# A change to a kernel

A Trainium2 kernel in raw Bass. Each change is traced through the code before it is run; then its result is given, and at the end why.

## The inputs

The reference program's inputs, by name, type and shape:

~~~text
x: float32 [4, 1024, 1024]
ctx_1024: float32 [4, 1024, 512]
L0_attn_w_qkv: float32 [1024, 3072]
L0_attn_w_out: float32 [1024, 1024]
L0_xattn_Wq: float32 [128, 512]
L0_xattn_bq: float32 [128]
L0_xattn_Wk: float32 [128, 512]
L0_xattn_bk: float32 [128]
L0_ffn_select_weight: float32 [8, 1024, 8]
L0_ffn_select_mean_diff: float32 [8, 1024]
L0_ffn_imp_center: float32 [8]
L0_ffn_imp_slope: float32 [8]
L0_ffn_lora_update: float32 [8, 1024, 8]
L0_ffn_lora_degen: float32 [8, 1024, 8]
L0_ffn_bias_w: float32 [8, 1024]
L0_ffn_debias_w: float32 [8, 1024]
~~~

## The kernel

This version passes the check below. Parts that the changes do not touch are left out, as marked.

~~~python
from contextlib import ExitStack
import concourse.bass as bass
from concourse import mybir
F32 = mybir.dt.float32
F32R = mybir.dt.float32r
BF16 = mybir.dt.bfloat16
F16 = mybir.dt.float16
I32 = mybir.dt.int32
ALU = mybir.AluOpType
ACT = mybir.ActivationFunctionType
AX_X = mybir.AxisListType.X
P = 128
BATCH, SEQ, DM = 4, 1024, 1024
HEADS, HD = 16, 64
PAIRS = HEADS // 2
TB = SEQ // P
KC = DM // P
CTX, CD = 512, 128
CC = CTX // P
CQ = SEQ // 4
EXPERTS, SEL, LOW = 8, 8, 8
FW = EXPERTS * SEL + EXPERTS * LOW + EXPERTS
GK = EXPERTS * LOW + EXPERTS
GR = GK + 1
HALF = 512
EPS = 1e-5
PARTS = 4
UP_X, UP_A = 2.0 ** 10, 2.0 ** 14
NORM = 2.0 ** -24
Q_OUT = 2.0 ** -17
O_OUT = 2.0 ** -14
MASKED = -2.0 ** 110
LEAST = 2.0 ** -40
PE_BODY = """
# ... lines 35 to 37 left out
DVE_BODY = """
# ... lines 39 to 41 left out
ACT_BODY = """
# ... lines 43 to 45 left out
POOL_BODY = """
    WH2+ H00 H01 H10 H11 H20 H21 H30 H31 H40 H41 H50 H51 WH0++ H60 H61 WH1++ H70 H71
"""
SP_BODY = """
    WD2+ T0 WS0+ T1 WS1+ T2 WS2+ T3 T4 WD0++ T5 T6 WD1++ T7 V+
"""
PE_TAIL = """
    S2 S3 M1- S4 G0 S5 G1 M0 S6 G2 B00 S7 G3 B01 B10 B11 M1 B20 N0 B21 N1 B30 N2 B31 N3 B40 N4 B41 N5 B50 N6 B51 N7
    B60 B61 B70 B71 Z00 Z01 Z10 Z11 Z20 Z21 Z30 F0 Z31 Z40 F1 D0 Z41 Z50 F2 D1 U0 Z51 Z60 F3 D2 U1 Z61 Z70 F4 D3 U2
    Z71 F5 D4 U3 P000+ P001+ P002+ P003+ P010+ P011+ P012+ P013+ F6 D5 U4 P100+ P101+ P102+ P103+ P110+ P111+
    P112+ P113+ F7 D6 U5 P200+ P201+ P202+ P203+ P210+ P211+ P212+ P213+ D7 U6 S0+ S1+ U7
"""
DVE_TAIL = """
    L70- L71- CL21 R0 X1 L00 L01 X2 R1 L10 L11 R2 X3 KL JL0 R3 OL1- X4 L20 L21 QL0 JL1 R4 L30 L31 X5 L40
    L41 QL1 JL2 R5 OL0 X6 L50 L51 R6 QL2 JL3 X7 L60 L61 R7 QL3 RA0 L70 L71 RA1 LB0 OL1 CX0 LL0 LB1 CR0 RA2 CX1 CLO0
    LB2 CR1 CX2 LL1 CLO1 CR2 RA3 CX3 CLO2 LB3 CR3 CX4 CLO3 CR4 RA4 CX5 CLO4 LB4 CR5 CX6 CLO5 CR6 RA5 CX7 CLO6 LB5
    CR7 CLO7 RA6 LB6 AB0+ AB1+ AL0+ RA7 LB7 AL1+
    AB2+ XB0 TB0 LL2 AL2+ AB3+ TL0 LL3 XB1 TB1 AL3+ AB4+ TL1 LL4 XB2 TB2 GA0 AL4+ AB5+ GB0 TL2 LL5 XB3 TB3 GA1
    WLO0 AL5+ AB6+ GB1 TL3 LL6 XB4 TB4 GA2 WLO1 Y0 AL6+ AB7+ GB2 TL4 LL7 XB5 TB5 GA3 WLO2 Y1 AL7+ GB3 TL5 XB6 TB6
    GA4 WLO3 Y2 GB4 TL6 XB7 TB7 GA5 WLO4 Y3 GB5 TL7 CL00+ CL01+ GA6 WLO5 Y4 GB6 CL10+ CL11+ GA7 WLO6 Y5 GB7 CL20+
    CL21+ WLO7 Y6 X0+ Y7
"""
ACT_TAIL = """
    E00 E01 CH21 E10 E11 E20 E21 KH JH0 E30 E31 OH1- QH0 JH1 E40 E41 E50 E51 QH1 JH2 OH0 E60 E61 QH2 JH3 E70 E71
    QH3 LX0 OH1 CE0 LX1 CE1 CE2 CE3 LX2 CE4 CE5 CE6 CE7 AX0+ AX1+ AX2+ TX0 LX3 AX3+ TX1
    LX4 AX4+ TX2 GE0 LX5 AX5+ TX3 GE1 WHI0 LX6 AX6+ TX4 GE2 WHI1 LX7 AX7+ TX5 GE3 WHI2 TX6 GE4 WHI3 TX7 GE5 WHI4
    CH00+ CH01+ GE6 WHI5 CH10+ CH11+ GE7 WHI6 CH20+ WHI7 CH21+
"""
POOL_TAIL = """
    H00 H01 H10 H11 H20 H21 H30 H31 H40 H41 H50 H51 H60 H61 H70 H71 LS0 LH0 CHI0 LS1 CHI1 LH1 LS2 CHI2 CHI3 LS3
    CHI4 CHI5 LS4 CHI6 LS5 CHI7 LS6 AS0+ AS1+ AH0+ LS7
    AH1+ AS2+ LH2 AH2+ TS0 AS3+ TH0 LH3 AH3+ TS1 AS4+ TH1 LH4 AH4+ TS2 AS5+ TH2 LH5 AH5+ TS3 AS6+ TH3 LH6
    AH6+ TS4 AS7+ TH4 LH7 AH7+ TS5 TH5 TS6 TH6 TS7 TH7
"""
SP_TAIL = """
    OI0 OI1 T0 T1 OI2 T2 OI3 JI2 T3 T4 JI3 T5 RI0 T6 RI1 T7 WD0+ WD1+ WD2+ RI2 RI3 CT0 LT0 CT1 RI4
    LT1 RI5 CT2 CT3 RI6 CT4 CT5 RI7 CT6 CT7 AI0+ AI1+ AI2+ AT0+ AT1+ AI3+ LT2 AT2+
    TT0 AI4+ LT3 AT3+ TT1 AI5+ LT4 AT4+ AI6+ TT2 LT5 AT5+ AI7+ TT3 LT6 YO0 AT6+ TT4 LT7 YO1 AT7+ TT5
    YO2 TT6 YO3 TT7 YO4 WD0++ YO5 WD1++ YO6 V+ YO7
"""
PE_START = """
    WC+ P000+ P001+ P002+ P003+ P100+ P101+ P102+ P103+ P200+ P201+ P202+ P203+ CS SC0 P010+ P011+ P012+ P013+
    P110+ P111+ P112+ P113+ WC++ P210+ P211+ P212+ P213+ S0+ S1+
"""
DVE_START = """
# ... lines 91 to 93 left out
ACT_START = """
    AX0+ AX1+ AX2+ WN0+ AX3+ WN1+ AX4+ WN2+ AX5+ AX6+ AX7+ CH00+ CH10+ CH20+ CH01+ WN0++ WN1++ CH11+ WN2++ CH21+ WI0+++ WI1+++
"""
POOL_START = """
    AS0+ AS1+ AH0+ AS2+ AH1+ AS3+ AH2+ AS4+ AH3+ WH0+ AS5+ AH4+ WH1+ AS6+ AH5+ WH2+ AS7+ AH6+ AH7+ CF WH0++ WH1++
"""
SP_START = """
# ... lines 101 to 103 left out
ONCE = {
# ... lines 105 to 128 left out
def steps(text):
    order = []
    for word in text.split():
        name = word.rstrip("+-")
        kind = name.rstrip("0123456789")
        order.append((kind, tuple(int(c) for c in name[len(kind):]), word.count("+") - word.count("-")))
    return order
def decoder_layer(nc, x, w_qkv, w_out, ctx_t, w_ctx, b_ctx, w_ffn, v_ffn, w_up, center, slope, out):
    es = ExitStack()
    with es:
        def sem(name):
            return es.enter_context(nc.semaphore(name))
        def sems(names):
            return [sem(n) for n in names.split()]
        def sb(stack, name, shape, dt=F32):
            return stack.enter_context(nc.sbuf_tensor(name, shape, dt))
# ... lines 145 to 156 left out
        neg_half, bias_c = sizes[:, 101:102], sizes[:, 102:104]
# ... lines 158 to 169 left out
        xt, wo = r1, r1
        o16 = r2[:, :].rearrange("p (t s k q) -> p t s k q", t=TB, s=2, k=KC)
        x1 = r2[:, :].bitcast(F32).rearrange("p (t d) -> p t d", t=TB)
        pt = r3[:, :]
# ... lines 174 to 183 left out
        vn = sb(es, "vn", [P, 2, 2, TB, P], F16)
# ... lines 185 to 189 left out
        pn = sb(es, "pn", [P, 2, 4 * SEQ], F16)
# ... lines 191 to 204 left out
        with ExitStack() as s2:
            wc_raw = sb(s2, "wc_raw", [P, 2, CC, CD])
            wc_hi = sb(s2, "wc_hi", [P, 2, CC, CD], F32R)
            wc_lo = sb(s2, "wc_lo", [P, 2, CC, CD], F32R)
        w16 = sb(es, "w16", [P, 3, 2, KC, P], F16)
        with ExitStack() as s3:
            qk_hi = sb(s3, "qk_hi", [P, 2, SEQ], F32R)
            qk_lo = sb(s3, "qk_lo", [P, 2, SEQ], F32R)
        with ExitStack() as s4:
            ffn_raw = sb(s4, "ffn_raw", [P, KC, FW])
            vec_raw = sb(s4, "vec_raw", [P, KC, 2 * EXPERTS])
            ffn_prod = sb(s4, "ffn_prod", [P, KC, FW])
            up_raw = sb(s4, "up_raw", [GK, DM])
            ones = sb(s4, "ones", [P, P])
        xn3 = sb(es, "xn3", [P, 2, DM])
        t3 = sb(es, "t3", [P, 2, 2, KC, P], F16)
        wo_raw = xn3[:, 0, :]
        wo16 = t3[:, :, :, :, :].rearrange("p i s k t -> p i s (k t)")
        wo_scan = [xn3[:, 0, :]] + [
            t3[:, i, :, :, :].rearrange("p s k t -> p (s k t)").bitcast(F32) for i in range(2)]
        w_pairs = nc.dram_tensor("w_pairs", (3 * PAIRS, P, 2 * KC * P), F16).ap()
        wo_pairs = nc.dram_tensor("wo_pairs", (P, 2, KC, DM), F16).ap()
        ps_s = es.enter_context(nc.psum_tensor("ps_s", [P, 2, DM], F32))
        ps_p = es.enter_context(nc.psum_tensor("ps_p", [P, 2, HALF], F32))
        ps_o = es.enter_context(nc.psum_tensor("ps_o", [P, 2, HALF], F32))
        set_in, set_cst, set_prod, set_mm, set_free, set_split, set_hi = sems(
            "set_in set_cst set_prod set_mm set_free set_split set_hi")
        scan_in = [sem(f"scan_in{s}") for s in range(3)]
        scan_ok, own_ok, own_turn, own_step, own_up, grp_part, grp_turn, grp_step, grp_ok, up_o_ok = sems(
            "scan_ok own_ok own_turn own_step own_up grp_part grp_turn grp_step grp_ok up_o_ok")
        w_in = [sem(f"w_in{s}") for s in range(3)]
        wo_in = sem("wo_in")
        wh_ok, w_ok, woh_ok, wo_ok, wo_ld = sems("wh_ok w_ok woh_ok wo_ok wo_ld")
        w_st = [sem(f"w_st{t}") for t in range(3)]
        w_ld = [sem(f"w_ld{t}") for t in range(3)]
        wo_st = [sem(f"wo_st{s}") for s in range(2)]
        part_ok, ch_ok, c_ok, v_in = sems("part_ok ch_ok c_ok v_in")
        s_ok, peak_ok, low_ok, e_ok, den_ok, r_ok, h_ok, l_ok = sems(
            "s_ok peak_ok low_ok e_ok den_ok r_ok h_ok l_ok")
        t_in = [sem(f"t_in{s}") for s in range(2)]
        m_ok, oh_ok, o_ok = sems("m_ok oh_ok o_ok")
# ... lines 246 to 258 left out
        f_mm, f_read, f_step, f_z, f_e, f_w, f_g, f_x, l_turn, lt_ok, ll_ok, u_mm, y_ok, y_out = sems(
            "f_mm f_read f_step f_z f_e f_w f_g f_x l_turn lt_ok ll_ok u_mm y_ok y_out")
# ... lines 261 to 266 left out
        OF_PAIR = set("WI WN WC WD WS WH WL P CH CL V S X E H L T R M OH OL".split())
        def walk(engine, attend, rest):
# ... lines 269 to 273 left out
            for n in range(BATCH * PAIRS):
                b, p = divmod(n, PAIRS)
                for kind, args, off in (tails if p == PAIRS - 1 else bodies)[engine]:
# ... lines 277 to 284 left out
                    if off == 0:
                        for once, which, back_by in steps(ONCE.get((engine, n, kind + "".join(map(str, args))), "")):
                            rest(once, which, b + back_by)
        def rows(j):
            return slice(HD * j, HD * j + HD)
        def half(h):
            return slice(h * HALF, (h + 1) * HALF)
        def block_of(t):
            return slice(t * P, (t + 1) * P)
        def scores(q):
            base = HALF * (q % 2) if q < PARTS else 0
            return slice(base, base + (q + 1) * P)
        def turn_of(n, t, h):
            return 6 * n + (3 * h + t if n == 0 else 2 * t + h)
        def proj_bank(n, t, h):
            return ps_s[:, 0, half(turn_of(n, t, h) % 2)] if n % PAIRS == 0 else ps_p[:, h, :]
        def raw(n, t):
            if n == 0 or n == 1 and t == 2:
                return first_raw[:, 3 if n else t, :]
            return w_raw[:, t, :] if t < 2 else xn3[:, 1, :]
        def x_in(T):
            return x1[:, T, :] if T < TB else c_probs[:, T % 2, :]
        def junk(n):
            return pt[:, 8 * SEQ:9 * SEQ].rearrange("p (t d) -> p t d", t=TB) if n < 2 else o16[:, :, 0, PAIRS - 1, :]
        def sum_of(n, t):
            c = 8 * t + n if n < 4 or t < 2 else 32 + n - 4
            return squares[:, c:c + 1]
        def scan_sum(e):
            c = 24 + e if e < 8 else 12 + e
            return squares[:, c:c + 1]
        def scale(n, t):
            return up_w[:, 3 * n + t:3 * n + t + 1]
        def sc(n):
            return back[:, n % PAIRS:n % PAIRS + 1]
        def ctx_bank(t):
            return ps_o[:, 1, t * CQ:(t + 1) * CQ]
        def out_bank(i):
            return ps_p[:, :, :].rearrange("p h d -> p (h d)") if i < 2 else ps_s[:, i % 2, :]
        def norm3(i):
            return xn3[:, i % 3, :] if i % 3 < 2 else w_raw[:, 1, :]
        def qk_part(n, t, s, cols):
            return qk16[n % 2][:, (2 * t + s) * SEQ + cols.start:(2 * t + s) * SEQ + cols.stop]
        def pn_part(q, j, s, width):
            at0 = (2 * j + s) * width
            return pn[:, q % 2, at0:at0 + width]
        def probs_part(q, j, width):
            return probs[q % 2][:, j * SEQ:j * SEQ + width]
        def room(q):
            g, i = divmod(q, PARTS)
            return (28 * i, 28) if g else (76 + 12 * i, 12)
        def turned(q):
            at0 = room(q)[0] * P
            return pt[:, at0:at0 + 4 * (q + 1) * P].rearrange("p (a q) -> p a q", q=P)
        def keys_of(g, j, s, kb):
            q, a = max(kb, PARTS * g), 2 * j + s
            at0, step = room(q)
            return bass.AP(pt.tensor, pt.offset + (at0 + a * (q + 1) + kb) * P,
                           [pt.ap[0], [(step + a) * P, PARTS * g + PARTS - q], [1, P]])
        def heads_out(g, s, p):
            return o16[:, PARTS * g:PARTS * g + PARTS, s, p, :]
        def heads_bank(g):
            return ps_o[:, g, :].rearrange("p (t q) -> p t q", q=P)
        with nc.Block() as block:
            @block.sync
            def _(sp):
                def attend(kind, a, n):
# ... lines 351 to 355 left out
                    elif kind == "WS":
                        t, = a
                        if n < PAIRS:
                            sp.wait_ge(w_ok, 3 * n + t + 1)
                            sp.dma_start(w_pairs[3 * n + t], w16[:, t, :, :, :].rearrange("p s c d -> p (s c d)")
                                         ).then_inc(w_st[t], 16)
# ... lines 362 to 370 left out
                            sp.wait_ge(part_ok, 6 * (n - 1) + 2 * t + 2)
                        sp.dma_start(w16[:, t, :, :, :].rearrange("p s c d -> p (s c d)"), w_pairs[3 * (n % PAIRS) + t]
                                     ).then_inc(w_ld[t], 16)
                    elif kind == "T":
                        q, = a
                        sp.wait_ge(l_ok, 2 * (TB * n + q) + 2)
                        if q >= PARTS + 2:
                            sp.wait_ge(m_ok, 2 * n + 1)
                        elif q < PARTS and n > 0:
                            sp.wait_ge(m_ok, 2 * n)
                            if n % PAIRS == 0:
                                sp.wait_ge(xm_ok, n)
                        sp.dma_start_transpose(turned(q), pn[:, q % 2, 0:4 * (q + 1) * P]).then_inc(t_in[q % 2], 16)
                    elif kind == "V":
                        sp.wait_ge(c_ok, 6 * n + 6)
                        if n >= 2:
                            sp.wait_ge(m_ok, 2 * n - 2)
                        sp.dma_start_transpose(vn[:, n % 2, :, :, :].rearrange("p s k d -> p (s k) d"),
                                               vt16[:, :, :].rearrange("p s d -> p (s d)")).then_inc(v_in, 16)
                def constants():
                    sp.dma_start(ffn_raw[:, :, :], w_ffn.rearrange("(k p) c -> p k c", p=P)).then_inc(set_in, 16)
                    sp.dma_start(vec_raw[:, :, :], v_ffn.rearrange("(k p) c -> p k c", p=P)).then_inc(set_in, 16)
                    sp.dma_start(up_raw[:, :], w_up).then_inc(set_in, 16)
                    sp.dma_start(center_b[:, :], center.broadcast_to([P, EXPERTS])).then_inc(set_in, 16)
                    sp.dma_start(slope_b[:, :], slope.broadcast_to([P, EXPERTS])).then_inc(set_in, 16)
                    sp.dma_start(bias_c[:, :], b_ctx).then_inc(set_in, 16)
                def rest(kind, a, b):
                    if kind == "SI":
# ... lines 399 to 408 left out
                    T = TB * b + i
# ... lines 410 to 423 left out
                    elif kind == "VI":
                        if i == 0:
                            sp.wait_ge(scan_ok, 12)
                        else:
                            sp.wait_ge(wo_ok, i)
                        sp.dma_start(wo_raw, w_out[i]).then_inc(wo_in, 16)
                    elif kind == "VS":
                        sp.wait_ge(wo_ok, i + 1)
                        sp.dma_start(wo_pairs[:, :, i, :], wo16[:, i % 2, :, :]).then_inc(wo_st[i % 2], 16)
                    elif kind == "OI":
                        sp.wait_ge(part_ok, 6 * PAIRS * (b + 1))
                        if b == 0:
                            for s in range(2):
                                sp.wait_ge(wo_st[s], 64)
                        sp.dma_start(wo[:, :, 2 * i:2 * i + 2, :].rearrange("p s k d -> p s (k d)"),
                                     wo_pairs[:, :, 2 * i:2 * i + 2, :].rearrange("p s k d -> p s (k d)")
                                     ).then_inc(wo_ld, 16)
                    elif kind == "KI":
                        sp.wait_ge(part_ok, 6 * PAIRS * (b + 1) - 4)
                        sp.dma_start(wc_raw[:, :, :, :], w_ctx).then_inc(k_in, 16)
                    elif kind == "JI":
                        if i >= 2:
                            sp.wait_ge(j_ok, 4 * b + i - 1)
                        elif b == 0:
                            sp.wait_ge(w_ok, 3 * PAIRS)
                        else:
                            sp.wait_ge(y_ok, TB * b)
                        sp.dma_start(ctx_raw[:, i % 2, :, :], ctx_t[b, :, :, i * CQ:(i + 1) * CQ]).then_inc(j_in[i % 2], 16)
                    elif kind == "RI":
                        if i >= 2:
# ... lines 454 to 457 left out
                    elif kind == "CT":
                        sp.wait_ge(n_lo, T + 1)
                        sp.wait_ge(m_ok, 2 * PAIRS * (b + 1))
                        sp.dma_start_transpose(at[:, :, :, :].rearrange("p s k q -> p (s k) q")[:, :, block_of(i)],
                                               cn[:, i % 2, :, :].rearrange("p s d -> p (s d)")
# ... lines 463 to 482 left out
            def _(pe):
                def three(ps, lhs, rhs, ks, start=True, stop=True):
                    for k in ks:
                        (lh, ll), (rh, rl) = lhs(k), rhs(k)
                        pe.matmul(ps, lh, rh, start=start and k == ks[0], stop=False)
                        pe.matmul(ps, lh, rl, start=False, stop=False)
                        mm = pe.matmul(ps, ll, rh, start=False, stop=stop and k == ks[-1])
                    return mm
                def attend(kind, a, n):
# ... lines 492 to 530 left out
                    elif kind == "S":
# ... lines 532 to 549 left out
                        for j in range(2):
                            mm = pe.matmul(ps_s[:, j, to.stop - P:to.stop], ident_bf[:, :], mask_bf[:, :],
                                           start=False, stop=True, skip_group_check=True)
                        mm.then_inc(s_ok, 1)
                    elif kind == "M":
                        g, = a
                        for s in range(2):
                            pe.wait_ge(t_in[s], 16 * (4 * n + 2 * g + 2))
                        pe.wait_ge(v_in, 16 * (n + 1))
                        if n > 0:
# ... lines 560 to 563 left out
                            pe.wait_ge(own_up, n + 3)
                        if n == 2 and g == 1:
                            pe.wait_ge(grp_ok, 2)
                        if p == PAIRS - 1 and g == 1:
                            pe.wait_ge(ql_ok, 8 * b + 8)
                        for kb in range(PARTS * g + PARTS):
                            c = max(kb - PARTS * g, 0) * P
                            for vs, s in ((0, 0), (0, 1), (1, 0)):
                                for j in range(2):
                                    mm = pe.matmul(ps_o[rows(j), g, c:HALF], vn[:, n % 2, vs, kb, rows(j)],
                                                   keys_of(g, j, s, kb), start=kb == 0 and vs == 0 and s == 0,
                                                   stop=kb == PARTS * g + PARTS - 1 and vs == 1)
                        mm.then_inc(m_ok, 1)
                def constants():
                    pe.wait_ge(set_prod, 1)
                    pe.wait_ge(set_cst, 1)
                    for k in range(KC):
                        mm = pe.matmul(ps_p[:, 0, 0:FW], ones[:, :], ffn_prod[:, k, :], start=k == 0, stop=k == KC - 1)
                    mm.then_inc(set_mm, 1)
                def rest(kind, a, b):
                    if kind == "SC":
# ... lines 585 to 590 left out
                        else:
                            pe.wait_ge(o_ok, 4)
                            pe.wait_ge(own_up, 4)
                            for t in range(2):
                                mm = pe.transpose(ps_o[:, 1, block_of(t)], part_max[:, 1 + t:2 + t].broadcast_to([P, P]),
                                                  ident[:, :])
                            mm.then_inc(grp_turn, 1)
                        return
                    if kind == "CS":
# ... lines 600 to 602 left out
                    T = TB * b + i
                    if kind == "G":
# ... lines 605 to 610 left out
                        for t in range(2):
                            three(ctx_bank(t), lambda c: (wc_hi[:, t, c, :], wc_lo[:, t, c, :]),
                                  lambda c: (ctx_hi[:, c, :], ctx_lo[:, c, :]), list(range(CC))).then_inc(g_mm, 1)
                    elif kind == "N":
                        if i == 0:
                            pe.wait_ge(ql_ok, 8 * b + 8)
                            pe.wait_ge(x1_ok, TB * b + 2)
                        else:
                            pe.wait_ge(ce_ok, T)
                        for t in range(2):
                            mm = three(ps_p[:, t, :], lambda c: (qk_hi[:, 0, block_of(i)], qk_lo[:, 0, block_of(i)]),
                                       lambda c: (qk_hi[:, 1, half(t)], qk_lo[:, 1, half(t)]), [0])
                        mm.then_inc(n_mm, 1)
                    elif kind == "B":
                        if h == 0:
                            if i == 0:
                                pe.wait_ge(o_ok, 2 * PAIRS * (b + 1) - 1)
                                pe.wait_ge(wo_ld, 64 * (b + 1))
                                pe.wait_ge(c_ok, 6 * PAIRS * (b + 1))
                            elif i == 1:
                                pe.wait_ge(x1_ok, T)
                            elif i < 4:
                                pe.wait_ge(e_ok, 2 * TB * PAIRS * (b + 1))
                            else:
                                pe.wait_ge(x1_ok, T - 1)
                            if i == PARTS:
                                pe.wait_ge(o_ok, 2 * PAIRS * (b + 1))
                        mm = three(out_bank(i)[:, half(h)], lambda c: (o16[:, i, 0, c, :], o16[:, i, 1, c, :]),
                                   lambda c: (wo[:, 0, c, half(h)], wo[:, 1, c, half(h)]), list(range(KC)))
                        if h == 1:
                            mm.then_inc(out_mm, 1)
                    elif kind == "Z":
                        if h == 0:
                            pe.wait_ge(t2_in, 16 * (T + 1))
                            if i == 0:
# ... lines 646 to 653 left out
                        if h == 1:
                            mm.then_inc(xm_ok, 1)
                    elif kind == "F":
                        pe.wait_ge(t3_in, 16 * (T + 1))
                        if T > 0:
                            pe.wait_ge(f_read, T)
                        three(ps_o[:, 0, 0:FW], lambda c: (t3[:, i % 2, 0, c, :], t3[:, i % 2, 1, c, :]),
                              lambda c: (ffn16[:, 0, c, :], ffn16[:, 1, c, :]), list(range(KC))).then_inc(f_mm, 1)
                    elif kind == "D":
                        pe.wait_ge(f_g, T + 1)
                        if T > 0:
                            pe.wait_ge(ll_ok, T)
                        pe.transpose(ps_o[0:GR, 1, 0:P], low_h[:, i % 2, :], ident[:, :]).then_inc(l_turn, 1)
                    elif kind == "U":
                        pe.wait_ge(ll_ok, T + 1)
                        if i == 0:
                            pe.wait_ge(ce_ok, TB * (b + 1))
                        else:
                            pe.wait_ge(y_ok, T)
                        for t in range(2):
                            mm = three(ps_p[:, t, :], lambda c: (lt_hi[:, :], lt_lo[:, :]),
# ... lines 675 to 678 left out
            def _(act):
# ... lines 680 to 730 left out
                def rest(kind, a, b):
# ... lines 732 to 740 left out
                    T = TB * b + i
# ... lines 742 to 754 left out
                            act.wait_ge(s_ok, TB * (PAIRS * (b + 1) - 1))
                        act.activation(ctx_hi[:, :, :], ctx_raw[:, i % 2, :, :], ACT.Copy).then_inc(jh_ok, 1)
                    elif kind == "QH":
                        act.wait_ge(g_mm, 8 * b + 2 * i + 2)
                        if b == 0 and i == 0:
                            act.wait_ge(wo_ok, KC)
                        for t in range(2):
                            act.activation(qk_hi[:, t, i * CQ:(i + 1) * CQ], ctx_bank(t), ACT.Identity,
                                           bias=bias_c[:, t:t + 1], scale=1.0).then_inc(qh_ok, 1)
                    elif kind == "CE":
                        act.wait_ge(n_low, T + 1)
                        if i < 2:
                            act.wait_ge(s_ok, TB * PAIRS * (b + 1))
                        else:
# ... lines 769 to 771 left out
                    elif kind == "LX":
# ... lines 773 to 775 left out
                        else:
                            for s in range(2):
                                act.wait_ge(t_in[s], 16 * 4 * PAIRS * (b + 1))
                        act.activation(xn2, x1[:, i, :], ACT.Identity, bias=sh2[:, i:i + 1],
                                       scale=rs2[:, i:i + 1]).then_inc(b_xn, 1)
# ... lines 781 to 791 left out
                    elif kind == "WHI":
                        act.wait_ge(l_turn, T + 1)
                        if T > 0:
                            act.wait_ge(u_mm, T)
                        act.activation(lt_hi[:, :], ps_o[0:GR, 1, 0:P], ACT.Copy).then_inc(lt_ok, 1)
                walk("ACT", attend, rest)
            @block.vector
            def _(dve):
                def pair_rest(to, bank, scale, rounded, ok):
                    dve.scalar_tensor_tensor(out=to, in0=bank, scalar=scale, in1=rounded, op0=ALU.mult,
                                             op1=ALU.subtract).then_inc(ok, 1)
                def stats(src, bn, mv, T, ok_bn, ok_mv):
                    for h in range(2):
                        ins = dve.bn_stats(bn[:, T % 2, h, :], src[:, half(h)])
                    ins.then_inc(ok_bn, 1)
                    dve.wait_ge(ok_bn, T + 1)
                    dve.bn_aggr(mv, bn[:, T % 2, :, :].rearrange("p h c -> p (h c)")).then_inc(ok_mv, 1)
# ... lines 809 to 863 left out
                    def then(ins, i):
                        ins.then_inc(step, 1)
                        dve.wait_ge(step, count + i)
# ... lines 867 to 877 left out
                def own_scales(n):
                    c = 3 * n
                    dve.wait_ge(own_turn, n + 1)
                    powers(slice(c, c + 3), (ps_o[:, 1, 0:3 * P], True), own_step, 4 * n)
                    dve.tensor_scalar(up_w[:, c:c + 3], inverse[:, :], 2.0 ** 13, None, ALU.mult)
                    dve.tensor_scalar(sc(n), power[:, c:c + 1], power[:, c + 1:c + 2], 2.0 ** -15, ALU.mult,
                                      ALU.mult)
                    dve.drain().then_inc(own_up, 1)
                    dve.wait_ge(own_up, n + 1)
                def out_sizes():
                    dve.wait_ge(own_ok, 12)
                    dve.wait_ge(scan_ok, 12)
                    dve.tensor_reduce(part_max[:, 1:3], squares[:, 16:32].rearrange("p (g i) -> p g i", i=8), AX_X,
                                      ALU.max).then_inc(grp_part, 1)
                def out_scales():
                    dve.wait_ge(grp_turn, 2)
                    powers(slice(25, 27), (ps_o[:, 1, 0:2 * P], True), grp_step, 4)
                    dve.tensor_copy(up_w[:, 25:26], inverse[:, 0:1])
                    dve.tensor_scalar(up_w[:, 26:27], inverse[:, 1:2], 2.0 ** 13, None, ALU.mult)
                    dve.tensor_scalar(c_out, power[:, 25:26], power[:, 26:27], 2.0 ** -19, ALU.mult, ALU.mult)
                    dve.drain().then_inc(grp_ok, 1)
                    dve.wait_ge(grp_ok, 2)
                def ffn_scale():
                    c = slice(24, 25)
                    dve.wait_ge(grp_turn, 1)
                    powers(c, (ps_p[:, 0, 0:P], False), grp_step, 0)
                    dve.tensor_scalar(up_w[:, c], inverse[:, 0:1], 2.0 ** 13, None, ALU.mult)
                    dve.tensor_scalar(c_ffn, power[:, c], 2.0 ** -23, None, ALU.mult)
                    dve.tensor_scalar(c_ffn2, power[:, c], -2.0 ** -22, None, ALU.mult)
                    dve.drain().then_inc(grp_ok, 1)
                    dve.wait_ge(grp_ok, 1)
                def constants():
                    dve.wait_ge(set_in, 96)
                    for lo_c, hi_c, src in ((0, 64, 0), (64, 128, EXPERTS)):
                        dve.tensor_tensor(
                            ffn_prod[:, :, lo_c:hi_c].rearrange("p k (n s) -> p k n s", s=SEL),
                            ffn_raw[:, :, lo_c:hi_c].rearrange("p k (n s) -> p k n s", s=SEL),
                            vec_raw[:, :, src:src + EXPERTS].unsqueeze(3).broadcast_to([P, KC, EXPERTS, SEL]), ALU.mult)
                    dve.tensor_tensor(ffn_prod[:, :, 128:FW], ffn_raw[:, :, 128:FW], vec_raw[:, :, 0:EXPERTS],
                                      ALU.mult).then_inc(set_prod, 1)
                    dve.tensor_reduce(part_max[:, 0:1], ffn_raw[:, :, :].rearrange("p k c -> p (k c)"), AX_X, ALU.max,
                                      apply_absolute_value=True).then_inc(grp_part, 1)
                    dve.memset(up_hi[EXPERTS * LOW:GR, :].bitcast(F32), 1.0)
                    dve.memset(up_lo[EXPERTS * LOW:GR, :].bitcast(F32), 0.0).then_inc(set_split, 1)
                    dve.wait_ge(set_split, 1)
                    dve.tensor_copy(up_hi[0:GK, :], up_raw[:, :]).then_inc(set_split, 1)
                    dve.wait_ge(set_split, 2)
                    dve.tensor_tensor(up_lo[0:GK, :], up_raw[:, :], up_hi[0:GK, :].bitcast(F32), ALU.subtract)
                    dve.wait_ge(set_mm, 1)
                    dve.tensor_copy(ffn_c[:, :], ps_p[:, 0, 0:FW]).then_inc(set_free, 1)
                def ffn_rest():
                    dve.wait_ge(set_hi, 1)
                    dve.scalar_tensor_tensor(out=ffn16[:, 1, :, :], in0=ffn_raw[:, :, :], scalar=up_w[:, 24:25],
                                             in1=ffn16[:, 0, :, :], op0=ALU.mult, op1=ALU.subtract)
                STEPS = 13
                def gate_step(ins, T, count):
                    ins.then_inc(f_step, 1)
                    dve.wait_ge(f_step, T * STEPS + count)
# ... lines 936 to 972 left out
                def rest(kind, a, b):
                    i, = a if a else (0,)
                    T = TB * b + i
# ... lines 976 to 1000 left out
                    elif kind == "VL":
                        dve.wait_ge(woh_ok, i + 1)
                        pair_rest(wo16[:, i % 2, 1, :], wo_raw, up_o[:, i:i + 1], wo16[:, i % 2, 0, :], wo_ok)
                    elif kind == "KL":
# ... lines 1005 to 1012 left out
                    elif kind == "QL":
                        if b == 0 and i == 0:
                            for s in range(2):
                                dve.wait_ge(wo_st[s], 64)
                        dve.wait_ge(qh_ok, 8 * b + 2 * i + 2)
                        for t in range(2):
                            r = slice(i * CQ, (i + 1) * CQ)
                            dve.scalar_tensor_tensor(out=qk_lo[:, t, r], in0=ctx_bank(t), scalar=bias_c[:, t:t + 1],
                                                     in1=qk_hi[:, t, r].bitcast(F32), op0=ALU.add,
                                                     op1=ALU.subtract).then_inc(ql_ok, 1)
                    elif kind == "CX":
                        c = slice(i, i + 1)
                        dve.wait_ge(n_mm, T + 1)
                        dve.tensor_reduce(c_peak[:, c], ps_p[:, :, :].rearrange("p h d -> p (h d)"), AX_X,
                                          ALU.max).then_inc(n_peak, 1)
                        dve.wait_ge(n_peak, T + 1)
                        dve.tensor_scalar(c_low[:, c], c_peak[:, c], -1.0, None, ALU.mult).then_inc(n_low, 1)
# ... lines 1030 to 1038 left out
                    elif kind == "RA":
                        dve.wait_ge(out_mm, T + 1)
                        dve.wait_ge(xr_in[i % 2], 16 * (T // 2 + 1))
                        dve.scalar_tensor_tensor(out=x1[:, i, :], in0=out_bank(i), scalar=c_out, in1=x_res[:, i % 2, :],
                                                 op0=ALU.mult, op1=ALU.add).then_inc(x1_ok, 1)
                    elif kind == "LB":
                        dve.wait_ge(x1_ok, T + 1)
# ... lines 1046 to 1049 left out
                    elif kind == "XB":
                        dve.wait_ge(xm_ok, T + 1)
                        dve.scalar_tensor_tensor(out=x1[:, i, :], in0=ps_s[:, i % 2, :], scalar=1.0 / (UP_X * UP_A),
                                                 in1=x1[:, i, :], op0=ALU.mult, op1=ALU.add).then_inc(x2_ok, 1)
                    elif kind == "TB":
                        dve.wait_ge(x2_ok, T + 1)
# ... lines 1056 to 1075 left out
            def _(pool):
                def rounded(to, src, scale, ok):
                    pool.tensor_scalar(to, src, scale, 1.0, ALU.mult, ALU.mult).then_inc(ok, 1)
                def sigma(T, mv, ve, rs, sh, ok_mv, ok_ve, ok_rs, ok_sh):
                    pool.wait_ge(ok_mv, T + 1)
                    pool.tensor_scalar(ve, mv[:, 1:2], EPS, UP_X ** -2, ALU.add, ALU.mult).then_inc(ok_ve, 1)
                    pool.wait_ge(ok_ve, T + 1)
                    pool.tensor_tensor(rs, ve, neg_half[:, :], ALU.pow).then_inc(ok_rs, 1)
                    pool.wait_ge(ok_rs, T + 1)
                    pool.tensor_scalar(sh, mv[:, 0:1], rs, -1.0, ALU.mult, ALU.mult).then_inc(ok_sh, 1)
# ... lines 1086 to 1106 left out
                def rest(kind, a, b):
# ... lines 1108 to 1113 left out
                    T = TB * b + i
# ... lines 1115 to 1167 left out
def kernel(x, ctx_1024, L0_attn_w_qkv, L0_attn_w_out, L0_xattn_Wq, L0_xattn_bq, L0_xattn_Wk, L0_xattn_bk,
# ... lines 1169 to 1173 left out
    def by_columns(w, n):
        return np.asarray(w).transpose(1, 0, 2).reshape(DM, n)
# ... lines 1176 to 1193 left out
    args = [nc.dram_tensor(f"in_{n}", a.shape, mybir.dt.from_np(a.dtype), kind="ExternalInput").ap()
            for n, a in arrays.items()]
    out = nc.dram_tensor("out", (BATCH, TB, P, DM), F32, kind="ExternalOutput").ap()
# ... lines 1197 to 1200 left out
~~~

## The check

Each version is built for the chip and then run in the instruction-level simulator with its race detector on. The run must end, and the outputs must be finite and agree with the reference within bounds. A version can fail by a data race, a semaphore race, a deadlock, NaN or inf, wrong values, a read of memory that it has not written, or a refusal by the build. The simulator fills memory that was never written with NaN and refuses most reads of bytes that still belong to an earlier tile. The race detector takes semaphore waits and drains, with what follows from them, as order. Queue order serves between TensorE's matmuls and transposes, except in the row-tile case below; on another engine it does not order a compute instruction's write after an earlier compute instruction's read, whatever the distance. It also counts as data races, when nothing orders them, two engines on one PSUM bank and 32-partition quadrant, reads included; two matmuls from different row tiles of one tiling mode into one bank and quadrant; and two Pool instructions in which different Q7 cores both read or both write the same 16 partitions, the cores being counted from each operand's start partition. A wait on an engine's compute instruction covers its earlier compute instructions. Most reads of SBUF or PSUM bytes last written under another tensor's name are refused, padding included.

## Change 1, to the kernel above

~~~diff
--- before.py
+++ after.py
@@ -56,7 +56,7 @@
     P112+ P113+ F7 D6 U5 P200+ P201+ P202+ P203+ P210+ P211+ P212+ P213+ D7 U6 S0+ S1+ U7
 """
 DVE_TAIL = """
-    L70- L71- CL21 R0 X1 L00 L01 X2 R1 L10 L11 R2 X3 KL JL0 R3 OL1- X4 L20 L21 QL0 JL1 R4 L30 L31 X5 L40
+    L70- L71- CL21 R0 X1 L00 L01 X2 R1 X3 L10 L11 R2 L20 L21 R3 KL JL0 OL1- X4 L30 L31 R4 QL0 JL1 X5 L40
     L41 QL1 JL2 R5 OL0 X6 L50 L51 R6 QL2 JL3 X7 L60 L61 R7 QL3 RA0 L70 L71 RA1 LB0 OL1 CX0 LL0 LB1 CR0 RA2 CX1 CLO0
     LB2 CR1 CX2 LL1 CLO1 CR2 RA3 CX3 CLO2 LB3 CR3 CX4 CLO3 CR4 RA4 CX5 CLO4 LB4 CR5 CX6 CLO5 CR6 RA5 CX7 CLO6 LB5
     CR7 CLO7 RA6 LB6 AB0+ AB1+ AL0+ RA7 LB7 AL1+
@@ -66,7 +66,7 @@
     CL21+ WLO7 Y6 X0+ Y7
 """
 ACT_TAIL = """
-    E00 E01 CH21 E10 E11 E20 E21 KH JH0 E30 E31 OH1- QH0 JH1 E40 E41 E50 E51 QH1 JH2 OH0 E60 E61 QH2 JH3 E70 E71
+    E00 E01 CH21 E10 E11 E20 E21 KH JH0 E30 E31 OH1- E40 E41 QH0 JH1 E50 E51 QH1 JH2 OH0 E60 E61 QH2 JH3 E70 E71
     QH3 LX0 OH1 CE0 LX1 CE1 CE2 CE3 LX2 CE4 CE5 CE6 CE7 AX0+ AX1+ AX2+ TX0 LX3 AX3+ TX1
     LX4 AX4+ TX2 GE0 LX5 AX5+ TX3 GE1 WHI0 LX6 AX6+ TX4 GE2 WHI1 LX7 AX7+ TX5 GE3 WHI2 TX6 GE4 WHI3 TX7 GE5 WHI4
     CH00+ CH01+ GE6 WHI5 CH10+ CH11+ GE7 WHI6 CH20+ WHI7 CH21+
@@ -78,7 +78,7 @@
     AH6+ TS4 AS7+ TH4 LH7 AH7+ TS5 TH5 TS6 TH6 TS7 TH7
 """
 SP_TAIL = """
-    OI0 OI1 T0 T1 OI2 T2 OI3 JI2 T3 T4 JI3 T5 RI0 T6 RI1 T7 WD0+ WD1+ WD2+ RI2 RI3 CT0 LT0 CT1 RI4
+    T0 T1 OI0 T2 T3 OI1 JI2 T4 OI2 JI3 OI3 T5 RI0 T6 RI1 T7 WD0+ WD1+ WD2+ RI2 RI3 CT0 LT0 CT1 RI4
     LT1 RI5 CT2 CT3 RI6 CT4 CT5 RI7 CT6 CT7 AI0+ AI1+ AI2+ AT0+ AT1+ AI3+ LT2 AT2+
     TT0 AI4+ LT3 AT3+ TT1 AI5+ LT4 AT4+ AI6+ TT2 LT5 AT5+ AI7+ TT3 LT6 YO0 AT6+ TT4 LT7 YO1 AT7+ TT5
     YO2 TT6 YO3 TT7 YO4 WD0++ YO5 WD1++ YO6 V+ YO7
@@ -208,16 +208,16 @@
             wc_lo = sb(s2, "wc_lo", [P, 2, CC, CD], F32R)
         w16 = sb(es, "w16", [P, 3, 2, KC, P], F16)
         with ExitStack() as s3:
-            qk_hi = sb(s3, "qk_hi", [P, 2, SEQ], F32R)
-            qk_lo = sb(s3, "qk_lo", [P, 2, SEQ], F32R)
+            qk_pair = sb(s3, "qk_pair", [P, 4, 2, 2, CQ], F32R)
         with ExitStack() as s4:
             ffn_raw = sb(s4, "ffn_raw", [P, KC, FW])
             vec_raw = sb(s4, "vec_raw", [P, KC, 2 * EXPERTS])
             ffn_prod = sb(s4, "ffn_prod", [P, KC, FW])
             up_raw = sb(s4, "up_raw", [GK, DM])
             ones = sb(s4, "ones", [P, P])
-        xn3 = sb(es, "xn3", [P, 2, DM])
-        t3 = sb(es, "t3", [P, 2, 2, KC, P], F16)
+        late = sb(es, "late", [P, 4 * 2 * KC * P], F16)
+        xn3 = late[:, 0:2 * 2 * DM].bitcast(F32).rearrange("p (s d) -> p s d", s=2)
+        t3 = late[:, 2 * 2 * DM:4 * 2 * KC * P].rearrange("p (i s k t) -> p i s k t", i=2, s=2, k=KC)
         wo_raw = xn3[:, 0, :]
         wo16 = t3[:, :, :, :, :].rearrange("p i s k t -> p i s (k t)")
         wo_scan = [xn3[:, 0, :]] + [
@@ -318,6 +318,12 @@
             return back[:, n % PAIRS:n % PAIRS + 1]
         def ctx_bank(t):
             return ps_o[:, 1, t * CQ:(t + 1) * CQ]
+        def qk_quarter(i, s, t):
+            return qk_pair[:, i, s, t, :]
+        def q_block(i, s):
+            return qk_pair[:, i // 2, s, 0, i % 2 * P:i % 2 * P + P]
+        def k_half(h, s):
+            return qk_pair[:, 2 * h:2 * h + 2, s, 1, :]
         def out_bank(i):
             return ps_p[:, :, :].rearrange("p h d -> p (h d)") if i < 2 else ps_s[:, i % 2, :]
         def norm3(i):
@@ -329,17 +335,26 @@
             return pn[:, q % 2, at0:at0 + width]
         def probs_part(q, j, width):
             return probs[q % 2][:, j * SEQ:j * SEQ + width]
-        def room(q):
+        def room(p, q):
             g, i = divmod(q, PARTS)
-            return (28 * i, 28) if g else (76 + 12 * i, 12)
-        def turned(q):
-            at0 = room(q)[0] * P
-            return pt[:, at0:at0 + 4 * (q + 1) * P].rearrange("p (a q) -> p a q", q=P)
-        def keys_of(g, j, s, kb):
-            q, a = max(kb, PARTS * g), 2 * j + s
-            at0, step = room(q)
-            return bass.AP(pt.tensor, pt.offset + (at0 + a * (q + 1) + kb) * P,
-                           [pt.ap[0], [(step + a) * P, PARTS * g + PARTS - q], [1, P]])
+            if g:
+                return pt, 28 * i, 28
+            if p == PAIRS - 1:
+                return late[:, :], 12 * i + 4 if i else 56, 12
+            return pt, 76 + 12 * i, 12
+        def turned(p, q):
+            where, at0, _ = room(p, q)
+            return where[:, at0 * P:(at0 + 4 * (q + 1)) * P].rearrange("p (a q) -> p a q", q=P)
+        def runs_of(p, g, kb):
+            q = max(kb, PARTS * g)
+            if p == PAIRS - 1 and q == 0:
+                return [(0, 1), (1, PARTS - 1)]
+            return [(q, PARTS * g + PARTS - q)]
+        def keys_of(p, j, s, kb, q, count):
+            a = 2 * j + s
+            where, at0, step = room(p, q)
+            return bass.AP(where.tensor, where.offset + (at0 + a * (q + 1) + kb) * P,
+                           [where.ap[0], [(step + a) * P, count], [1, P]])
         def heads_out(g, s, p):
             return o16[:, PARTS * g:PARTS * g + PARTS, s, p, :]
         def heads_bank(g):
@@ -374,13 +389,21 @@
                     elif kind == "T":
                         q, = a
                         sp.wait_ge(l_ok, 2 * (TB * n + q) + 2)
-                        if q >= PARTS + 2:
+                        if n % PAIRS == PAIRS - 1 and q < PARTS:
+                            if n < PAIRS:
+                                for s in range(2):
+                                    sp.wait_ge(wo_st[s], 64)
+                            else:
+                                sp.wait_ge(y_ok, TB * (n // PAIRS))
+                        elif n % PAIRS == PAIRS - 1:
+                            sp.wait_ge(m_ok, 2 * n)
+                        elif q >= PARTS + 2:
                             sp.wait_ge(m_ok, 2 * n + 1)
                         elif q < PARTS and n > 0:
                             sp.wait_ge(m_ok, 2 * n)
                             if n % PAIRS == 0:
                                 sp.wait_ge(xm_ok, n)
-                        sp.dma_start_transpose(turned(q), pn[:, q % 2, 0:4 * (q + 1) * P]).then_inc(t_in[q % 2], 16)
+                        sp.dma_start_transpose(turned(n % PAIRS, q), pn[:, q % 2, 0:4 * (q + 1) * P]).then_inc(t_in[q % 2], 16)
                     elif kind == "V":
                         sp.wait_ge(c_ok, 6 * n + 6)
                         if n >= 2:
@@ -567,12 +590,13 @@
                         if p == PAIRS - 1 and g == 1:
                             pe.wait_ge(ql_ok, 8 * b + 8)
                         for kb in range(PARTS * g + PARTS):
-                            c = max(kb - PARTS * g, 0) * P
-                            for vs, s in ((0, 0), (0, 1), (1, 0)):
-                                for j in range(2):
-                                    mm = pe.matmul(ps_o[rows(j), g, c:HALF], vn[:, n % 2, vs, kb, rows(j)],
-                                                   keys_of(g, j, s, kb), start=kb == 0 and vs == 0 and s == 0,
-                                                   stop=kb == PARTS * g + PARTS - 1 and vs == 1)
+                            for q, count in runs_of(p, g, kb):
+                                c = q % PARTS * P
+                                for vs, s in ((0, 0), (0, 1), (1, 0)):
+                                    for j in range(2):
+                                        mm = pe.matmul(ps_o[rows(j), g, c:c + count * P], vn[:, n % 2, vs, kb, rows(j)],
+                                                       keys_of(p, j, s, kb, q, count), start=kb == 0 and vs == s == 0 and q % PARTS == 0,
+                                                       stop=kb == PARTS * g + PARTS - 1 and vs == 1)
                         mm.then_inc(m_ok, 1)
                 def constants():
                     pe.wait_ge(set_prod, 1)
@@ -618,14 +642,13 @@
                         else:
                             pe.wait_ge(ce_ok, T)
                         for t in range(2):
-                            mm = three(ps_p[:, t, :], lambda c: (qk_hi[:, 0, block_of(i)], qk_lo[:, 0, block_of(i)]),
-                                       lambda c: (qk_hi[:, 1, half(t)], qk_lo[:, 1, half(t)]), [0])
+                            mm = three(ps_p[:, t, :], lambda c: (q_block(i, 0), q_block(i, 1)),
+                                       lambda c: (k_half(t, 0), k_half(t, 1)), [0])
                         mm.then_inc(n_mm, 1)
                     elif kind == "B":
                         if h == 0:
                             if i == 0:
                                 pe.wait_ge(o_ok, 2 * PAIRS * (b + 1) - 1)
-                                pe.wait_ge(wo_ld, 64 * (b + 1))
                                 pe.wait_ge(c_ok, 6 * PAIRS * (b + 1))
                             elif i == 1:
                                 pe.wait_ge(x1_ok, T)
@@ -635,8 +658,12 @@
                                 pe.wait_ge(x1_ok, T - 1)
                             if i == PARTS:
                                 pe.wait_ge(o_ok, 2 * PAIRS * (b + 1))
-                        mm = three(out_bank(i)[:, half(h)], lambda c: (o16[:, i, 0, c, :], o16[:, i, 1, c, :]),
-                                   lambda c: (wo[:, 0, c, half(h)], wo[:, 1, c, half(h)]), list(range(KC)))
+                        for g in range(PARTS):
+                            if (i, h) == (0, 0):
+                                pe.wait_ge(wo_ld, 64 * b + 16 * (g + 1))
+                            mm = three(out_bank(i)[:, half(h)], lambda c: (o16[:, i, 0, c, :], o16[:, i, 1, c, :]),
+                                       lambda c: (wo[:, 0, c, half(h)], wo[:, 1, c, half(h)]), [2 * g, 2 * g + 1],
+                                       g == 0, g == PARTS - 1)
                         if h == 1:
                             mm.then_inc(out_mm, 1)
                     elif kind == "Z":
@@ -758,8 +785,10 @@
                         act.wait_ge(g_mm, 8 * b + 2 * i + 2)
                         if b == 0 and i == 0:
                             act.wait_ge(wo_ok, KC)
+                        if i == 1:
+                            act.wait_ge(m_ok, 2 * PAIRS * (b + 1) - 1)
                         for t in range(2):
-                            act.activation(qk_hi[:, t, i * CQ:(i + 1) * CQ], ctx_bank(t), ACT.Identity,
+                            act.activation(qk_quarter(i, 0, t), ctx_bank(t), ACT.Identity,
                                            bias=bias_c[:, t:t + 1], scale=1.0).then_inc(qh_ok, 1)
                     elif kind == "CE":
                         act.wait_ge(n_low, T + 1)
@@ -1016,9 +1045,8 @@
                                 dve.wait_ge(wo_st[s], 64)
                         dve.wait_ge(qh_ok, 8 * b + 2 * i + 2)
                         for t in range(2):
-                            r = slice(i * CQ, (i + 1) * CQ)
-                            dve.scalar_tensor_tensor(out=qk_lo[:, t, r], in0=ctx_bank(t), scalar=bias_c[:, t:t + 1],
-                                                     in1=qk_hi[:, t, r].bitcast(F32), op0=ALU.add,
+                            dve.scalar_tensor_tensor(out=qk_quarter(i, 1, t), in0=ctx_bank(t), scalar=bias_c[:, t:t + 1],
+                                                     in1=qk_quarter(i, 0, t).bitcast(F32), op0=ALU.add,
                                                      op1=ALU.subtract).then_inc(ql_ok, 1)
                     elif kind == "CX":
                         c = slice(i, i + 1)
~~~

### Trace

1. The hunks in order.
   - DVE_TAIL: X3, L20/L21 and L30/L31 move ahead; KL/JL0, OL1- and QL0/JL1 move later.
   - ACT_TAIL: E40 E41 go before QH0 JH1.
   - SP_TAIL: OI0 to OI3 are spread among T0 to T5, and JI2/JI3 shift.
   - Buffers: `qk_hi`/`qk_lo` become `qk_pair` [P,4,2,2,256]; `xn3` and `t3` become views of `late`, 8192 F16 columns.
   - Helpers: `qk_quarter`, `q_block`, `k_half`.
   - `room`, `turned`, `runs_of`, `keys_of`: in the last pair, q<4 lives in `late`.
   - T: new waits on wo_st, y_ok and m_ok.
   - M: loops over runs, with a narrower start.
   - N: new operands.
   - B: one wait on wo_ld 64(b+1) becomes four, 64b+16(g+1), and K is cut into four pairs.
   - QH: wait on m_ok for i==1. QL: new operands.

2. Space. Old `qk` took 2·(2·1024·4) = 16384 bytes; `qk_pair` takes 4·2·2·256·4 = 16384. Old xn3 took 8192 and t3 8192; `late` takes 16384. There is no growth. s3 and s4 close before `late` is allocated, so `qk_pair`, the s4 constants and `late` start at the same place. Quarter i of `qk_pair` is 4096 bytes, or 16 blocks of 128 F16, so it covers `late` blocks 16i to 16i+15.

3. Do the turned blocks fit? For p=7, q=0 takes 56..59, q=1 takes 16..23, q=2 takes 28..39 and q=3 takes 40..55. All are disjoint and below 64. `keys_of` from q=1 with step 12+a lands at 16+2a+kb, 28+3a+kb and 40+4a+kb, which matches `turned`. q=0 is off the line, and `runs_of` gives it its own run. The addresses hold.

4. Does quarter 0 or 1 of `qk_pair` crush keys that M0 still needs? Quarter 0 is blocks 0..15, untouched by T. Quarter 1 is blocks 16..31, holding q=1 and part of q=2. QH1 waits `m_ok >= 2 * PAIRS * (b + 1) - 1`, which is 15 at b=0: M0 of n=7. Quarters 2 and 3 are written later on ACT, and QL1 onward waits on qh_ok. M0 reads the bytes while `late` is still their last writer's name. Closed.

5. May T0..T3 of n=7 overwrite earlier data? `xn3[:, 1, :]` (blocks 16..31) is raw slot 2. SP passed `w_ok >= 3 * n + t + 1` for n=7, t=2 in WS2+ of n=6, so w_ok was 24. The wo16 stores are covered by both wo_st at 64. For b>0, `y_ok >= TB * b` follows the previous batch's norm and FFN use. T4..T7 in `pt` wait m_ok 2n=14, so M of n=6 is finished; the small tiles no longer lie in pt blocks 76 and up, so m_ok 2n+1 is not needed. Closed.

6. Does QH1 waiting for M0 lock the engines? M0 needs t_in of T0..T3, hence L30/L31. DVE now has these before QL0 and JL1. SP issues T0 T1 OI0 T2 T3 before OI1 and JI2. PE reaches M0 after S5 and G1; QL0 and JL1 come before QL1 on DVE, and QH0 and JH1 before QH1 on ACT. JI3's `j_ok >= 4b+2` is met by JL1, before L40/L41. OI0 needs part_ok 48(b+1), from projections issued before this tail. No cycle appears in the printed lines; the waits of G, S, X and L are partly left out.

7. M's start flag. For p=7, g=0, kb=0, the q=0 run writes columns 0..127 with start, once per 64-row half j; the run q=1, count 3 has start False on columns 128..511. The Trainium skill's page "PSUM — Partial Sum Buffer" says first_mm clears the bits over the whole 2 KiB bank on the quadrants written, and a later matmul overwrites where the bit is clear. Rows 0..63 and 64..127 are different quadrants. The first write to 128..511 therefore overwrites and the next two add, giving correct sums. Whether a group check objects to columns that no start matmul named is not shown.

8. N's operands. `q_block(5, 0)` is quarter 2, columns 128..255, hence queries 640..767. `k_half(1, s)` is quarters 2 and 3, [P,2,256], 512 moving columns into a 512-column bank. QH and QL write each quarter with t=0 as q and t=1 as k, so the data agree.

9. B's waits. OI issues four DMAs per batch, all `.then_inc(wo_ld, 16)`. Before, one wait at 64(b+1) asked for all of them, an unambiguous count. Now at b=0 the thresholds are 16, 32, 48 and 64, and g=0 reads `wo[:, 0, 0:2]`, written by OI0, after wo_ld >= 16. Is OI0 complete before OI1 can add? SP between them runs T2 and T3; those wait on l_ok, at b=0 on wo_st and, for b>0, on y_ok. None of these depends on OI0. OI1's own waits are part_ok and, at b=0, wo_st. Nothing on SP waits on wo_ld.

10. Could something close this by queue order? The Trainium skill's page "DMA: Bandwidth & Descriptors" says completion is not FIFO per issuing engine, and that two DMAs in flight on one semaphore can let a lower threshold pass before the first has landed, since the second's early engine completions fill the count. Here OI3 can supply part or all of the third 16 that B00 waits for. The wait at 64 fixes the set.

11. Does another wait of PE before B00 cover OI2? B00 waits o_ok 15 and c_ok 48, and PE has passed M1, whose t_in waits cover the transposes. SP issues T0 to T3 before OI2, so their completions say nothing of it. The order between OI2's landing and the g=2 read thus rests only on the ambiguous count. Spreading the OIs out in SP_TAIL changes the likely timing.

12. Weighing. The buffer moves, keys, flags and T waits close on printed lines; the group check is a small open risk. The wo_ld wait at 64b+48 can be met by different DMAs' increments from batch 0 onward. The forecast is a semaphore race on wo_ld, with the unordered read of `wo` as its consequence.

Verdict before the run: it fails with a semaphore race (chance of passing: 10 in 100).

### Result

The version failed with a semaphore race.

~~~text
SemaphoreRace: PE (I-4502) waits for semaphore $128 wo_ld >= 48, which can be met by SP (I-399) (incremented it to 48) and also by SP (I-405) (incremented it to 64): on hardware the wait may pass after either.
~~~

## Trying a fix

Steps 9, 10 and 12 found this fault. The message's `wo_ld >= 48` is the wait with g=2 and b=0; I-399 raises the count to 48, I-405 to 64, so I-405 can stand in for an unfinished load. Each `OI` needs its own semaphore.

~~~diff
--- before.py
+++ after.py
@@ -235,5 +235,6 @@
         w_in = [sem(f"w_in{s}") for s in range(3)]
         wo_in = sem("wo_in")
-        wh_ok, w_ok, woh_ok, wo_ok, wo_ld = sems("wh_ok w_ok woh_ok wo_ok wo_ld")
+        wh_ok, w_ok, woh_ok, wo_ok = sems("wh_ok w_ok woh_ok wo_ok")
+        wo_ld = [sem(f"wo_ld{g}") for g in range(PARTS)]
         w_st = [sem(f"w_st{t}") for t in range(3)]
         w_ld = [sem(f"w_ld{t}") for t in range(3)]
@@ -461,5 +462,5 @@
                         sp.dma_start(wo[:, :, 2 * i:2 * i + 2, :].rearrange("p s k d -> p s (k d)"),
                                      wo_pairs[:, :, 2 * i:2 * i + 2, :].rearrange("p s k d -> p s (k d)")
-                                     ).then_inc(wo_ld, 16)
+                                     ).then_inc(wo_ld[i], 16)
                     elif kind == "KI":
                         sp.wait_ge(part_ok, 6 * PAIRS * (b + 1) - 4)
@@ -661,5 +662,5 @@
                         for g in range(PARTS):
                             if (i, h) == (0, 0):
-                                pe.wait_ge(wo_ld, 64 * b + 16 * (g + 1))
+                                pe.wait_ge(wo_ld[g], 16 * (b + 1))
                             mm = three(out_bank(i)[:, half(h)], lambda c: (o16[:, i, 0, c, :], o16[:, i, 1, c, :]),
                                        lambda c: (wo[:, 0, c, half(h)], wo[:, 1, c, half(h)]), [2 * g, 2 * g + 1],
~~~

Each semaphore then receives one increment of 16 per batch, so 16(b+1) names one load of two K chunks. The next batch's increment follows `part_ok` from later projections, hence the earlier PE wait. Three more semaphores should likely fit. A left-out use of `wo_ld` would break, and the narrower start in `M` or the new `late` waits could show a fault hidden so far; both look sound. Chance of passing: 80 in 100.

The patched version passed the check.

The run confirms the repair in the check; the patched version was not run on a chip. The patch cures the fault and keeps the four partial waits and the loads' overlap, at the price of three semaphores. "Each `OI` needs its own semaphore" is too strong: an SP wait for the preceding load before each next one would also order the counts. The try's statement that the next batch's increment follows PE's earlier wait rests on the lines that raise `part_ok`, which are left out.

## Why change 1 failed

The rule that decides the case is in the Trainium skill's page "DMA: Bandwidth & Descriptors": loads in flight on one semaphore can fill each other's count, and only the full total says that all have landed. Before the change, the single wait for `64 * (b + 1)` asked for that total. A chip can be harmed too, because the matmul may read its part of `wo` before it lands.

The trace in hindsight. The forecast before the run was right, and steps 9 and 10 decided it.

Step 11 is false where it says "PE has passed M1". PE_TAIL reads `M0 S6 G2 B00 S7 G3 B01 B10 B11 M1`, so at B00 this tail's M0 has been passed and its M1 has not. The conclusion stands, since M0's `t_in` waits cover T0 to T3, which SP issues before OI2. Step 12 goes too far where it says that the `T` waits close on printed lines: the lines that raise `w_ok` and `y_ok`, on which step 5 leans, are left out.

The message names one threshold; why the lower two were not reported is not shown. The patched version keeps the narrowed start flag, which settles step 7's doubt and its values in the simulator. It also passes with the aliasing and waits of steps 4 to 6, of which step 6 leaned partly on left-out waits.

To carry over. When a wait asks for only a part of what several DMAs add to a shared semaphore, check that each increment which the wait does not count is ordered after the wait or after the increments that it counts, or give each DMA its own semaphore; issue order on one queue does not supply this.
